# Selective gated scan layer followed by product-key expert feed-forward with normalisations

A Trainium2 kernel in raw Bass, and a series of changes to it. Each change is traced through the code, then its result is given.

The first phase transposes and projects eight chunks of 512 tokens on the tensor engine, forms decay and input terms on the scalar engine, runs a scan on the vector engine and adds the gated output projection back into `x1`. A normalisation phase follows, after which a software-pipelined loop over m handles 256 tokens per step: similarity scores, top-8 selection over 20 candidate sums, packed sorting words, one-hot scatter matmuls copied out into `pn`, Gelu expert activations in `gl`, and a final normalised store. Each engine has its own instruction stream, and all but the sync engine have their own loop over m from 0 to NS, where NS is 16 and NCH is 8. Named semaphores order everything, and each `wait` names a running count such as `m * 2 + 2`; a value of 0 or less makes `wait` return without waiting. PSUM is cut by hand into eight banks, and most of the loop's SBUF buffers hold one or two steps' worth of data.

## The inputs

The reference program's inputs, by name, type and shape:

~~~text
L0_attn_x: float32 [4, 1024, 128]
L0_attn_W_in: float32 [128, 128]
L0_attn_W_select: float32 [128, 128]
L0_attn_W_gate: float32 [128, 128]
L0_attn_W_out: float32 [128, 128]
L0_attn_W_delta: float32 [128, 128]
L0_attn_log_a: float32 [128]
L0_ffn_gamma: float32 [128]
L0_ffn_beta: float32 [128]
L0_ffn_w_q: float32 [2048, 128]
L0_ffn_keys: float32 [8, 32, 2, 128]
L0_ffn_key_in: float32 [1024, 128]
L0_ffn_key_out: float32 [1024, 128]
~~~

## The kernel

This version passes the check below.

~~~python
from contextlib import ExitStack
import concourse.bass as bass
from concourse import mybir
ALU = mybir.AluOpType
ACT = mybir.ActivationFunctionType
AX_X = mybir.AxisListType.X
F32 = mybir.dt.float32
F16 = mybir.dt.float16
U16 = mybir.dt.uint16
U32 = mybir.dt.uint32
I32 = mybir.dt.int32
P = 128
LN_EPS = 1e-5
BN_EPS = 1e-5
W_SCALE = 2.0 ** 14
RANK = 4096.0
CODE_BASE = 128
def seqffn_kernel(nc, x, w_in, w_select, w_gate, w_out, w_delta, log_a, gamma, beta, w_q, keys,
                  key_in, key_out, out):
    B, S, D = x.shape
    H, NK, _, KD = keys.shape
    NE = NK * NK
    TOPK = 8
    T = B * S // P
    CH = 4
    CW = CH * P
    NCH = T // CH
    GR = 4
    NG = NCH // GR
    ROW_CH = S // CW
    ROWS = 2 * H
    RH = 2 * H
    NCAND = 20
    SL = H * TOPK
    NS = T // 2
    SW = 2 * P
    NI, NJ = 64, 16
    JR = NJ // 2
    assert D == P and KD == P and NK == 32 and H == 8 and NE == NI * NJ and GR % ROW_CH == 0
    x_v = x.rearrange("b (n p e) d -> p (b n) e d", p=P, e=2)
    out_v = out.rearrange("b (n p e) d -> p (b n) e d", p=P, e=2)
    with ExitStack() as ctx:
        def sb(name, shape, dt=F32):
            return ctx.enter_context(nc.sbuf_tensor(name, shape, dt))
        def sem(name):
            return ctx.enter_context(nc.semaphore(name))
        psum = ctx.enter_context(nc.psum_tensor("psum", [P, 8 * 512], F32))
        def bank(i):
            return psum[:, i * 512:(i + 1) * 512]
        ident = sb("ident", [P, P])
        ident16 = sb("ident16", [P, P], F16)
        iota_i = sb("iota_i", [P, NI + NJ, 2], I32)
        iota = sb("iota", [P, NI + NJ, 2], F16)
        eps = sb("eps", [P, 1])
        cols = sb("cols", [P, 3])
        a_base = sb("a_base", [P, 1])
        neg_a = sb("neg_a", [P, 1])
        nat = sb("nat", [P, 17, P])
        trn = sb("trn", [P, 17, P])
        ko = sb("ko", [P, NJ, P])
        msim = sb("msim", [P, ROWS * NK])
        wq = sb("wq", [P, ROWS, P])
        arena = sb("arena", [P, 24576])
        xT, absd, ex1, lnd, relu, sp, decay, tin, sel, gate, states, outg = (
            arena[:, i * GR * CW:(i + 1) * GR * CW].rearrange("p (k w) -> p k w", k=GR) for i in range(12))
        st1 = sb("st1", [P, T, 6])
        mv1 = sb("mv1", [P, T, 2])
        rstd1 = sb("rstd1", [P, T])
        x1 = sb("x1", [P, T, P])
        x1T = sb("x1T", [P, T * P])
        bst = sb("bst", [P, NCH, 6])
        bmv = sb("bmv", [P, 2])
        bsd = sb("bsd", [P, 1])
        bsc = sb("bsc", [P, 2])
        xn = sb("xn", [P, 2, P])
        sims = sb("sims", [P, 2, ROWS, NK])
        vals = sb("vals", [P, 2, RH, TOPK])
        idx = sb("idx", [P, 2, RH, TOPK], U32)
        ixf = sb("ixf", [P, RH, TOPK])
        iyf = sb("iyf", [P, RH, TOPK])
        cand = sb("cand", [P, RH, NCAND])
        code = sb("code", [P, RH, NCAND])
        top = sb("top", [P, RH, TOPK])
        dif = sb("dif", [P, RH, NCAND])
        ex = sb("ex", [P, RH * NCAND])
        above = sb("above", [P, RH, NCAND])
        sgn = sb("sgn", [P, RH * NCAND])
        words = sb("words", [P, 2, RH, NCAND])
        picked = sb("picked", [P, 2, RH, TOPK])
        exk = sb("exk", [P, RH, TOPK])
        zsum = sb("zsum", [P, RH])
        zinv = sb("zinv", [P, RH])
        wk = sb("wk", [P, RH, TOPK])
        codes = sb("codes", [P, 2, 2 * SL], U16)
        lists = sb("lists", [P, 4, 2 * SL], F16)
        listsT = sb("listsT", [P, 4, P], F16)
        XW, YW = P * NI // 2, P * NJ // 2
        hots = arena[:, 0:XW + 3 * YW].bitcast(F16)
        hotx = hots[:, 0:2 * XW].rearrange("p (g i s) -> p g i s", i=NI, s=2)
        hoty = hots[:, 2 * XW:2 * XW + 2 * YW].rearrange("p (g j s) -> p g j s", j=NJ, s=2)
        hotw = hots[:, 2 * XW + 2 * YW:].rearrange("p (w g j s) -> p w g j s", w=2, j=NJ, s=2)
        AW = NJ * P
        at_pn = XW + 3 * YW
        pn = arena[:, at_pn:at_pn + 2 * AW].rearrange("p (u j w) -> p u j w", u=2, j=NJ)
        at_gl = at_pn + 2 * AW
        gl = arena[:, at_gl:at_gl + 4 * AW].rearrange("p (u j w) -> p u j w", u=4, j=NJ)
        zf = nat[:, 0:CH, :]
        st2 = sb("st2", [P, CH, 6])
        mv2 = sb("mv2", [P, CH, 2])
        rstd2 = sb("rstd2", [P, CH])
        nmr2 = sb("nmr2", [P, CH])
        outb = nat[:, CH:2 * CH, :]
        words16 = words[:, :, :, :].rearrange("p w h c -> p w (h c)").bitcast(U16).rearrange(
            "p w (c s) -> p w c s", s=2)
        picked16 = picked[:, :, :, :].rearrange("p w h k -> p w (h k)").bitcast(U16).rearrange(
            "p w (k s) -> p w k s", s=2)
        ex16 = ex[:, :].bitcast(U16).rearrange("p (c s) -> p s c", s=2)
        exk16 = exk[:, :, :].rearrange("p h k -> p (h k)").bitcast(U16).rearrange(
            "p (k s) -> p s k", s=2)
        b_xT, b_delta, b_in, b_sel, b_gate = bank(0), (bank(1), bank(2)), bank(3), bank(4), bank(5)
        b_y1 = (bank(6), bank(7))
        b_w, b_m = (bank(7), bank(6), bank(0), bank(1), bank(2)), bank(0)
        b_x1T = tuple(bank(1 + i) for i in range(GR))
        b_sim, b_p, b_g = (bank(0), bank(1)), 2, (bank(4), bank(5))
        b_lists = bank(7)[:, 0:256].bitcast(F16)
        y2 = psum[:, 6 * 512:8 * 512].rearrange("p (e w) -> p e w", e=2)[:, :, 256:512].rearrange(
            "p e (m d) -> p e m d", m=2)
        names = """iota_done ld_w ld_wout ld_keys ld_rest ld_x0 ld_x1 ld_x2 ld_x3 ld_x4 ld_x5 ld_x6 ld_x7 c_ident c_iota
            c_misc w_trn w_evac m_mm m_evac c_cols c_nega
            xT_mm xT_evac z_delta z_in z_sel z_gate abs_done relu_done e_done ln_done sp_raw sp_done decay_done
            tin_done sel_done gate_done upd_done scan_done gated y1_mm x1_sum st1_done mv1_done sd1 rstd1_done
            nrm x1T_mm x1T_evac bst_done bmv_done bsd_done bsd_inv bsc_half bsc_mu bsc_done
            xn_done sim_mm sims_ready vals_done idx_done ixf_done cand_done top_done dif_done ex_done
            lo_done code_done dt_done sgn_done hi_done picked_done exk_done codes_done z_done zinv_done
            wk_done whi_done wlo_done conv_done lists_mm lists_evac hoty_done hot_done
            p_mm p_evac g_mm gelu_done a_done a_tail y2_mm zf_done st2_done mv2_done sd2 rstd2_done nmr2_done
            out_done stored""".split()
        s = {n: sem(n) for n in names}
        W_GROUPS = ((0, 4), (4, 5), (5, 9), (9, 13), (13, 17))
        block = ctx.enter_context(nc.Block())
        def wait(eng, name, value):
            if value <= 0:
                return
            eng.wait_ge(s[name], value)
        def by_parity(cols):
            return cols.rearrange("d (m p e) -> d m e p", p=P, e=2)
        @block.sync
        def _(sp_eng):
            for c in range(NCH):
                sp_eng.dma_start(x1[:, c * CH:(c + 1) * CH, :].rearrange("p (m e) d -> p m e d", e=2),
                                 x_v[:, 2 * c:2 * c + 2]).then_inc(s[f"ld_x{c}"], 16)
                if c == 0:
                    for n, w in enumerate((w_delta, w_in, w_select, w_gate)):
                        sp_eng.dma_start(nat[:, n, :], w).then_inc(s["ld_w"], 16)
            for g in range(2):
                sp_eng.dma_start(nat[:, 5 + 2 * g:7 + 2 * g, :],
                                 keys[4 * g:4 * g + 4].rearrange("h k p d -> (h k) p d")).then_inc(s["ld_keys"], 16)
            for b in range(2):
                half = slice(64 * b, 64 * b + 64)
                sp_eng.dma_start(nat[half, 9:17, :],
                                 key_in.rearrange("(i c b) d -> b i c d", c=JR, b=2)[b]).then_inc(s["ld_keys"], 16)
                sp_eng.dma_start(ko[half, :, :],
                                 key_out.rearrange("(i j) d -> i j d", j=NJ)).then_inc(s["ld_keys"], 16)
            sp_eng.dma_start(wq[:, :, :], w_q.rearrange("(r k) d -> k r d", k=P)).then_inc(s["ld_keys"], 16)
            for q in range(NCH):
                wait(sp_eng, "out_done", q + 1)
                sp_eng.dma_start(out_v[:, 2 * q:2 * q + 2],
                                 outb.rearrange("p (m e) d -> p m e d", e=2)).then_inc(s["stored"], 16)
            sp_eng.wait_ge(s["stored"], 16 * NCH)
        @block.gpsimd
        def _(pool):
            pool.memset(ident[:, :], 0.0)
            pool.memset(ident16[:, :], 0.0)
            pool.memset(eps[:, :], LN_EPS).then_inc(s["c_misc"], 1)
            pool.wait_ge(s["c_misc"], 1)
            for m in (ident, ident16):
                pool.affine_select(out=m[:, :], in_=m[:, :], compare_op=ALU.not_equal, fill=1.0, base=0,
                                   pattern=[[-1, P]], channel_multiplier=1).then_inc(s["c_ident"], 1)
            pool.iota(iota_i[:, 0:NI], pattern=[[NJ, NI], [0, 2]], base=0, channel_multiplier=0)
            pool.iota(iota_i[:, NI:], pattern=[[1, NJ], [0, 2]], base=0, channel_multiplier=0).then_inc(s["c_iota"], 1)
            def update(g, k):
                c = g * GR + k
                wait(pool, "tin_done", c + 1)
                wait(pool, "sel_done", c + 1)
                pool.tensor_tensor(tin[:, k], tin[:, k], sel[:, k], ALU.mult).then_inc(s["upd_done"], 1)
            def gate_out(g, k):
                c = g * GR + k
                wait(pool, "scan_done", c + 1)
                wait(pool, "gate_done", c + 1)
                wait(pool, "y1_mm", c + 1 - GR)
                pool.tensor_tensor(outg[:, k], states[:, k], gate[:, k], ALU.mult).then_inc(s["gated"], 1)
            for g in range(NG):
                for k in range(GR if g else 0):
                    gate_out(g - 1, k)
                for k in range(GR):
                    update(g, k)
            for k in range(GR):
                gate_out(NG - 1, k)
            def candidate_sums(m):
                wait(pool, "vals_done", m * 2 + 2)
                wait(pool, "top_done", m)
                wait(pool, "dt_done", m)
                vx, vy = vals[:, 0], vals[:, 1]
                pool.tensor_tensor(cand[:, :, 0:8], vx[:, :, 0:1].to_broadcast([P, RH, 8]), vy, ALU.add)
                pool.tensor_tensor(cand[:, :, 8:12], vx[:, :, 1:2].to_broadcast([P, RH, 4]), vy[:, :, 0:4], ALU.add)
                pool.tensor_tensor(cand[:, :, 12:16].rearrange("p h (a b) -> p h a b", a=2),
                                   vx[:, :, 2:4].unsqueeze(3).to_broadcast([P, RH, 2, 2]),
                                   vy[:, :, 0:2].unsqueeze(2).to_broadcast([P, RH, 2, 2]), ALU.add)
                pool.tensor_tensor(cand[:, :, 16:20], vx[:, :, 4:8], vy[:, :, 0:1].to_broadcast([P, RH, 4]),
                                   ALU.add).then_inc(s["cand_done"], 1)
                wait(pool, "cand_done", m + 1)
                wait(pool, "ex_done", m)
                pool.tensor_tensor(dif[:, :, :], cand[:, :, :], cand[:, :, 0:1].to_broadcast([P, RH, NCAND]),
                                   ALU.subtract).then_inc(s["dif_done"], 1)
            def candidate_codes(m):
                wait(pool, "idx_done", m * 2 + 2)
                pool.tensor_copy(iyf[:, :, :], idx[:, 1])
                pool.tensor_scalar(ixf[:, :, :], idx[:, 0], float(CODE_BASE), float(NK), ALU.add, ALU.mult).then_inc(
                    s["ixf_done"], 1)
                wait(pool, "ixf_done", m + 1)
                wait(pool, "hi_done", m)
                iy = iyf[:, :, :]
                pool.tensor_tensor(code[:, :, 0:8], ixf[:, :, 0:1].to_broadcast([P, RH, 8]), iy, ALU.add)
                pool.tensor_tensor(code[:, :, 8:12], ixf[:, :, 1:2].to_broadcast([P, RH, 4]), iy[:, :, 0:4], ALU.add)
                pool.tensor_tensor(code[:, :, 12:16].rearrange("p h (a b) -> p h a b", a=2),
                                   ixf[:, :, 2:4].unsqueeze(3).to_broadcast([P, RH, 2, 2]),
                                   iy[:, :, 0:2].unsqueeze(2).to_broadcast([P, RH, 2, 2]), ALU.add)
                pool.tensor_tensor(code[:, :, 16:20], ixf[:, :, 4:8], iy[:, :, 0:1].to_broadcast([P, RH, 4]),
                                   ALU.add).then_inc(s["code_done"], 1)
            def over_eighth(m):
                wait(pool, "top_done", m + 1)
                wait(pool, "sgn_done", m)
                pool.tensor_tensor(above[:, :, :], cand[:, :, :], top[:, :, 7:8].to_broadcast([P, RH, NCAND]),
                                   ALU.subtract).then_inc(s["dt_done"], 1)
            def halves(m):
                wait(pool, "lists_mm", m)
                wait(pool, "wk_done", m + 1)
                flat = wk[:, :, :].rearrange("p h k -> p (h k)")
                pool.tensor_copy(lists[:, 2, :], flat).then_inc(s["whi_done"], 1)
                wait(pool, "whi_done", m + 1)
                pool.tensor_tensor(lists[:, 3, :], flat, lists[:, 2, :], ALU.subtract).then_inc(s["wlo_done"], 1)
            def weigh(m):
                wait(pool, "p_evac", m * 2 + 2)
                wait(pool, "gelu_done", (m // 2 + 1) * JR)
                for r in range(4):
                    js = slice(4 * r, 4 * r + 4)
                    pool.tensor_tensor(gl[:, m % 4, js], pn[:, m % 2, js], gl[:, m % 4, js],
                                       ALU.mult).then_inc(s["a_done"], 1)
            for m in range(NS + 1):
                if m < NS:
                    candidate_sums(m)
                if m >= 1:
                    halves(m - 1)
                if m >= 2:
                    weigh(m - 2)
                if m < NS:
                    candidate_codes(m)
                    over_eighth(m)
        @block.scalar
        def _(act):
            act.dma_start(cols[:, 0:1], log_a.rearrange("(d o) -> d o", o=1)).then_inc(s["ld_rest"], 16)
            act.dma_start(cols[:, 1:2], gamma.rearrange("(d o) -> d o", o=1)).then_inc(s["ld_rest"], 16)
            act.dma_start(cols[:, 2:3], beta.rearrange("(d o) -> d o", o=1)).then_inc(s["ld_rest"], 16)
            act.dma_start(nat[:, 4, :], w_out).then_inc(s["ld_wout"], 16)
            def weights_out(g):
                lo, hi = W_GROUPS[g]
                act.wait_ge(s["w_trn"], g + 1)
                act.activation(trn[:, lo:hi, :], b_w[g][:, 0:(hi - lo) * P], ACT.Copy).then_inc(s["w_evac"], 1)
            weights_out(0)
            act.wait_ge(s["ld_rest"], 48)
            act.activation(a_base[:, :], cols[:, 0:1], ACT.Sigmoid).then_inc(s["c_cols"], 1)
            act.wait_ge(s["c_cols"], 1)
            act.mul(neg_a[:, :], a_base[:, :], -1.0).then_inc(s["c_nega"], 1)
            def group(g):
                for k in range(GR):
                    c = g * GR + k
                    wait(act, "z_delta", c + 1)
                    wait(act, "e_done", c + 1 - GR)
                    act.activation(absd[:, k], b_delta[k % 2], ACT.Abs).then_inc(s["abs_done"], 1)
                    wait(act, "z_in", c + 1)
                    wait(act, "scan_done", c + 1 - GR)
                    act.activation(tin[:, k], b_in, ACT.Tanh).then_inc(s["tin_done"], 1)
                    wait(act, "abs_done", c + 1)
                    wait(act, "ln_done", c + 1 - GR)
                    act.activation(ex1[:, k], absd[:, k], ACT.Exp, scale=-1.0).then_inc(s["e_done"], 1)
                for k in range(GR):
                    c = g * GR + k
                    wait(act, "e_done", c + 1)
                    wait(act, "sp_raw", c + 1 - GR)
                    act.activation(lnd[:, k], ex1[:, k], ACT.Ln, bias=1.0).then_inc(s["ln_done"], 1)
                if g == 0:
                    weights_out(1)
                for k in range(GR):
                    c = g * GR + k
                    wait(act, "z_sel", c + 1)
                    wait(act, "upd_done", c + 1 - GR)
                    act.activation(sel[:, k], b_sel, ACT.Sigmoid).then_inc(s["sel_done"], 1)
                    wait(act, "z_gate", c + 1)
                    wait(act, "gated", c + 1 - GR)
                    act.activation(gate[:, k], b_gate, ACT.Sigmoid).then_inc(s["gate_done"], 1)
                for k in range(GR):
                    c = g * GR + k
                    wait(act, "sp_done", c + 1)
                    wait(act, "scan_done", c + 1 - GR)
                    act.activation(decay[:, k], sp[:, k], ACT.Exp, scale=neg_a[:, 0:1]).then_inc(s["decay_done"], 1)
            act.wait_ge(s["c_nega"], 1)
            for g in range(NG):
                group(g)
            for g in range(2, 5):
                weights_out(g)
            act.wait_ge(s["mv1_done"], 6)
            act.wait_ge(s["c_misc"], 1)
            act.activation(rstd1[:, :], mv1[:, :, 1], ACT.Sqrt, bias=eps[:, 0:1]).then_inc(s["sd1"], 1)
            act.wait_ge(s["m_mm"], 1)
            act.activation(msim[:, :], b_m, ACT.Copy).then_inc(s["m_evac"], 1)
            for c in range(NCH):
                wait(act, "x1T_mm", c + 1)
                act.activation(x1T[:, c * CW:(c + 1) * CW], b_x1T[c % GR], ACT.Copy).then_inc(s["x1T_evac"], 1)
            act.wait_ge(s["bmv_done"], 1)
            act.activation(bsd[:, :], bmv[:, 1:2], ACT.Sqrt, bias=eps[:, 0:1]).then_inc(s["bsd_done"], 1)
            act.wait_ge(s["bsc_done"], 1)
            act.wait_ge(s["x1T_evac"], NCH)
            def normed(m):
                wait(act, "sim_mm", m * 2)
                act.activation(xn[:, :, :].rearrange("d t (g e) -> d t g e", e=2),
                               x1T[:, m * SW:(m + 1) * SW].rearrange("d (e t g) -> d t g e", e=2, t=2),
                               ACT.Identity, bias=bsc[:, 1:2], scale=bsc[:, 0:1]).then_inc(s["xn_done"], 1)
            def sims_out(m):
                for t in range(2):
                    wait(act, "sim_mm", m * 2 + (t + 1))
                    wait(act, "idx_done", m * 2 - 1 + t)
                    act.activation(sims[:, t].rearrange("p r k -> p (r k)"), b_sim[t], ACT.Copy).then_inc(
                        s["sims_ready"], 1)
            def exps(m):
                wait(act, "dif_done", m + 1)
                wait(act, "lo_done", m)
                act.activation(ex[:, :], dif[:, :, :].rearrange("p h c -> p (h c)"), ACT.Exp).then_inc(s["ex_done"], 1)
            def low_halves(m):
                wait(act, "ex_done", m + 1)
                wait(act, "picked_done", m)
                act.activation(words16[:, :, :, 0], ex16, ACT.Copy).then_inc(s["lo_done"], 1)
            def signs(m):
                wait(act, "dt_done", m + 1)
                wait(act, "hi_done", m)
                act.activation(sgn[:, :], above[:, :, :].rearrange("p h c -> p (h c)"), ACT.Sign).then_inc(s["sgn_done"], 1)
            def convert(m):
                wait(act, "codes_done", m + 1)
                wait(act, "lists_mm", m)
                act.activation(lists[:, 0:2, :], codes[:, :, :], ACT.Copy).then_inc(s["conv_done"], 1)
            def lists_out(m):
                wait(act, "lists_mm", m + 1)
                wait(act, "hot_done", m * 2)
                act.activation(listsT[:, :, :].rearrange("p f t -> p (f t)"), b_lists, ACT.Copy).then_inc(s["lists_evac"], 1)
            def p_out(m, hf):
                wait(act, "p_mm", m * 2 + hf + 1)
                if hf == 0:
                    wait(act, "a_done", (m - 1) * 4)
                src = psum[:, b_p * 512:(b_p + 2) * 512].rearrange("p (t g j) -> p t g j", t=2, j=NJ)
                dst = pn[:, m % 2].rearrange("p j (t g) -> p t g j", t=2)[:, :, 32 * hf:32 * hf + 32]
                act.activation(dst, src, ACT.Copy, scale=1.0 / W_SCALE).then_inc(s["p_evac"], 1)
            def gelus(q):
                wait(act, "y2_mm", q * 2 - 2)
                for r in range(JR):
                    wait(act, "g_mm", q * JR + (r + 1))
                    act.activation(gl[:, (2 * q) % 4:(2 * q) % 4 + 2, 2 * r:2 * r + 2, :].rearrange("p m j w -> p j m w"),
                                   b_g[r % 2].rearrange("p (j m w) -> p j m w", j=2, m=2), ACT.Gelu).then_inc(
                                       s["gelu_done"], 1)
            def spread2(q):
                wait(act, "mv2_done", q + 1)
                wait(act, "nmr2_done", q)
                wait(act, "out_done", q)
                act.activation(rstd2[:, :], mv2[:, :, 1], ACT.Sqrt, bias=eps[:, 0:1]).then_inc(s["sd2"], 1)
            def norm_out(q):
                wait(act, "nmr2_done", q + 1)
                wait(act, "stored", q * 16)
                for t in range(CH):
                    end = act.activation(outb[:, t, :], zf[:, t, :], ACT.Identity, bias=nmr2[:, t:t + 1],
                                         scale=rstd2[:, t:t + 1])
                end.then_inc(s["out_done"], 1)
            normed(0)
            sims_out(0)
            normed(1)
            for m in range(NS + 1):
                if m >= 1:
                    signs(m - 1)
                if m >= 2:
                    p_out(m - 2, 1)
                if 2 <= m + 1 < NS:
                    normed(m + 1)
                if m < NS:
                    exps(m)
                if m >= 1:
                    convert(m - 1)
                if m < NS:
                    low_halves(m)
                if m >= 1:
                    lists_out(m - 1)
                if m % 2 and m < NS:
                    gelus(m // 2)
                if m + 1 < NS:
                    sims_out(m + 1)
                if m >= 4 and m % 2 == 0:
                    spread2(m // 2 - 2)
                    norm_out(m // 2 - 2)
                if m >= 1:
                    p_out(m - 1, 0)
            p_out(NS - 1, 1)
            spread2(NCH - 1)
            norm_out(NCH - 1)
        @block.vector
        def _(dve):
            dve.wait_ge(s["c_iota"], 1)
            dve.tensor_copy(iota[:, :, :], iota_i[:, :, :]).then_inc(s["iota_done"], 1)
            def evac_x(g, k):
                c = g * GR + k
                wait(dve, "xT_mm", c + 1)
                wait(dve, "z_gate", c + 1 - GR)
                dve.tensor_copy(by_parity(xT[:, k]), b_xT.rearrange("d (m e p) -> d m e p", m=2, e=2)).then_inc(
                    s["xT_evac"], 1)
            def positive_part(g, k):
                c = g * GR + k
                wait(dve, "abs_done", c + 1)
                wait(dve, "sp_raw", c + 1 - GR)
                dve.tensor_scalar(relu[:, k], b_delta[k % 2], 0.0, None, ALU.max).then_inc(s["relu_done"], 1)
            def softplus(g, k):
                c = g * GR + k
                wait(dve, "ln_done", c + 1)
                wait(dve, "relu_done", c + 1)
                wait(dve, "decay_done", c + 1 - GR)
                dve.tensor_tensor(sp[:, k], relu[:, k], lnd[:, k], ALU.add).then_inc(s["sp_raw"], 1)
                wait(dve, "sp_raw", c + 1)
                dve.tensor_scalar(sp[:, k], sp[:, k], 1e-4, None, ALU.max).then_inc(s["sp_done"], 1)
            def scan(g, k):
                c = g * GR + k
                wait(dve, "upd_done", c + 1)
                wait(dve, "decay_done", c + 1)
                wait(dve, "gated", c + 1 - GR)
                wait(dve, "scan_done", c)
                dve.tensor_tensor_scan(states[:, k], decay[:, k], tin[:, k],
                                       0.0 if k % ROW_CH == 0 else states[:, k - 1, CW - 1:CW],
                                       ALU.mult, ALU.add).then_inc(s["scan_done"], 1)
            def add_y(g, k):
                c = g * GR + k
                wait(dve, "y1_mm", c + 1)
                mine = x1[:, c * CH:(c + 1) * CH, :]
                dve.tensor_tensor(mine, b_y1[k % 2].rearrange("p (t d) -> p t d", t=CH), mine, ALU.add).then_inc(s["x1_sum"], 1)
                wait(dve, "x1_sum", c + 1)
                for t in range(CH):
                    dve.bn_stats(st1[:, c * CH + t, :], x1[:, c * CH + t, :]).then_inc(s["st1_done"], 1)
            evac_x(0, 0)
            for g in range(NG):
                for k in range(GR):
                    if k + 1 < GR:
                        evac_x(g, k + 1)
                    if g > 0:
                        scan(g - 1, k)
                    positive_part(g, k)
                for k in range(GR):
                    softplus(g, k)
                if g > 0:
                    for k in range(GR):
                        add_y(g - 1, k)
                if g + 1 < NG:
                    evac_x(g + 1, 0)
            for k in range(GR):
                scan(NG - 1, k)
            for k in range(GR):
                add_y(NG - 1, k)
            dve.wait_ge(s["st1_done"], T)
            dve.tensor_tensor(mv1[:, :, 0], st1[:, :, 1], st1[:, :, 4], ALU.add).then_inc(s["mv1_done"], 1)
            dve.tensor_tensor(mv1[:, :, 1], st1[:, :, 1], st1[:, :, 4], ALU.subtract).then_inc(s["mv1_done"], 1)
            dve.tensor_tensor(rstd1[:, :], st1[:, :, 2], st1[:, :, 5], ALU.add).then_inc(s["mv1_done"], 1)
            dve.wait_ge(s["mv1_done"], 3)
            dve.tensor_scalar(mv1[:, :, 0], mv1[:, :, 0], 0.5, None, ALU.mult).then_inc(s["mv1_done"], 1)
            dve.scalar_tensor_tensor(out=mv1[:, :, 1], in0=mv1[:, :, 1], scalar=0.25, in1=mv1[:, :, 1],
                                     op0=ALU.mult, op1=ALU.mult).then_inc(s["mv1_done"], 1)
            dve.wait_ge(s["mv1_done"], 5)
            dve.scalar_tensor_tensor(out=mv1[:, :, 1], in0=rstd1[:, :], scalar=1.0 / D, in1=mv1[:, :, 1],
                                     op0=ALU.mult, op1=ALU.add).then_inc(s["mv1_done"], 1)
            dve.wait_ge(s["sd1"], 1)
            dve.reciprocal(rstd1[:, :], rstd1[:, :]).then_inc(s["rstd1_done"], 1)
            dve.wait_ge(s["rstd1_done"], 1)
            def norm_x1(c):
                for n in range(c * CH, (c + 1) * CH):
                    end = dve.tensor_scalar(x1[:, n, :], x1[:, n, :], mv1[:, n:n + 1, 0], rstd1[:, n:n + 1],
                                            ALU.subtract, ALU.mult)
                end.then_inc(s["nrm"], 1)
            def batch_stats(c):
                wait(dve, "x1T_evac", c + 1)
                dve.bn_stats(bst[:, c, :], b_x1T[c % GR]).then_inc(s["bst_done"], 1)
            for c in range(NCH):
                norm_x1(c)
                if c >= 2:
                    batch_stats(c - 2)
            batch_stats(NCH - 2)
            batch_stats(NCH - 1)
            dve.wait_ge(s["bst_done"], NCH)
            dve.bn_aggr(bmv[:, :], bst[:, :, :]).then_inc(s["bmv_done"], 1)
            dve.wait_ge(s["bsd_done"], 1)
            dve.reciprocal(bsd[:, :], bsd[:, :]).then_inc(s["bsd_inv"], 1)
            dve.wait_ge(s["bsd_inv"], 1)
            dve.tensor_tensor(bsc[:, 0:1], bsd[:, :], cols[:, 1:2], ALU.mult).then_inc(s["bsc_half"], 1)
            dve.wait_ge(s["bsc_half"], 1)
            dve.tensor_tensor(bsd[:, :], bsc[:, 0:1], bmv[:, 0:1], ALU.mult).then_inc(s["bsc_mu"], 1)
            dve.wait_ge(s["bsc_mu"], 1)
            dve.tensor_tensor(bsc[:, 1:2], cols[:, 2:3], bsd[:, :], ALU.subtract).then_inc(s["bsc_done"], 1)
            def greatest(m):
                for t in range(2):
                    wait(dve, "sims_ready", m * 2 + (t + 1))
                    for r in range(ROWS):
                        p, h = r // H, r % H
                        end = dve.max(vals[:, p, t * H + h, :], sims[:, t, r, :])
                    end.then_inc(s["vals_done"], 1)
            def indices(m):
                for t in range(2):
                    wait(dve, "vals_done", m * 2 + (t + 1))
                    for r in range(ROWS):
                        p, h = r // H, r % H
                        end = dve.max_index(idx[:, p, t * H + h, :], vals[:, p, t * H + h, :], sims[:, t, r, :])
                    end.then_inc(s["idx_done"], 1)
            def top_sums(m):
                wait(dve, "cand_done", m + 1)
                for r in range(RH):
                    end = dve.max(top[:, r, :], cand[:, r, :])
                end.then_inc(s["top_done"], 1)
            def pack(m):
                wait(dve, "code_done", m + 1)
                wait(dve, "sgn_done", m + 1)
                wait(dve, "picked_done", m)
                dve.scalar_tensor_tensor(
                    out=words16[:, :, :, 1],
                    in0=sgn[:, :].unsqueeze(1).to_broadcast([P, 2, RH * NCAND]), scalar=RANK,
                    in1=code[:, :, :].rearrange("p h c -> p (h c)").unsqueeze(1).to_broadcast([P, 2, RH * NCAND]),
                    op0=ALU.mult, op1=ALU.add).then_inc(s["hi_done"], 1)
            def pick(m):
                wait(dve, "lo_done", m + 1)
                wait(dve, "hi_done", m + 1)
                for w in range(2):
                    for r in range(RH):
                        end = dve.max(picked[:, w, r, :], words[:, w, r, :])
                end.then_inc(s["picked_done"], 1)
            def weights_and_codes(m):
                wait(dve, "conv_done", m)
                wait(dve, "picked_done", m + 1)
                dve.tensor_copy(exk16, picked16[:, :, :, 0]).then_inc(s["exk_done"], 1)
                dve.tensor_scalar(codes[:, 0, :], picked16[:, 0, :, 1], NE - NJ, None, ALU.bitwise_and)
                wait(dve, "exk_done", m + 1)
                dve.reduce_sum(zsum[:, :], exk[:, :, :], AX_X).then_inc(s["z_done"], 1)
                dve.tensor_scalar(codes[:, 1, :], picked16[:, 0, :, 1], NJ - 1, None,
                                  ALU.bitwise_and).then_inc(s["codes_done"], 1)
                wait(dve, "z_done", m + 1)
                dve.reciprocal(zinv[:, :], zsum[:, :]).then_inc(s["zinv_done"], 1)
                wait(dve, "zinv_done", m + 1)
                wait(dve, "wlo_done", m)
                dve.scalar_tensor_tensor(out=wk[:, :, :], in0=exk[:, :, :], scalar=W_SCALE,
                                         in1=zinv[:, :].unsqueeze(2).to_broadcast([P, RH, TOPK]), op0=ALU.mult,
                                         op1=ALU.mult).then_inc(s["wk_done"], 1)
            def hots_of(m, hf):
                at = slice(32 * hf, 32 * hf + 32)
                def spread(f, n):
                    v = listsT[:, f, 64 * hf:64 * hf + 64].rearrange("p (g s) -> p g s", s=2)
                    return v.unsqueeze(2).to_broadcast([P, 32, n, 2])
                wait(dve, "lists_evac", m + 1)
                dve.tensor_tensor(hoty[:, at], iota[:, NI:].unsqueeze(1).to_broadcast([P, 32, NJ, 2]),
                                  spread(1, NJ), ALU.is_equal).then_inc(s["hoty_done"], 1)
                wait(dve, "p_mm", m * 2 - 1 + hf)
                dve.tensor_tensor(hotx[:, at], iota[:, 0:NI].unsqueeze(1).to_broadcast([P, 32, NI, 2]),
                                  spread(0, NI), ALU.is_equal)
                wait(dve, "hoty_done", m * 2 + hf + 1)
                dve.tensor_tensor(hotw[:, 0, at], hoty[:, at], spread(2, NJ), ALU.mult)
                dve.tensor_tensor(hotw[:, 1, at], hoty[:, at], spread(3, NJ), ALU.mult).then_inc(s["hot_done"], 1)
            def residual(q):
                wait(dve, "out_done", q)
                wait(dve, "y2_mm", q * 2 + 2)
                dve.tensor_tensor(zf.rearrange("p (m e) d -> p m e d", e=2), y2.rearrange("p e m d -> p m e d"),
                                  x1[:, q * CH:(q + 1) * CH, :].rearrange("p (m e) d -> p m e d", e=2),
                                  ALU.add).then_inc(s["zf_done"], 1)
                wait(dve, "zf_done", q + 1)
                for t in range(CH):
                    end = dve.bn_stats(st2[:, t, :], zf[:, t, :])
                end.then_inc(s["st2_done"], 1)
                wait(dve, "st2_done", q + 1)
                for t in range(CH):
                    end = dve.bn_aggr(mv2[:, t, :], st2[:, t, :])
                end.then_inc(s["mv2_done"], 1)
            def scales(q):
                wait(dve, "sd2", q + 1)
                dve.reciprocal(rstd2[:, :], rstd2[:, :]).then_inc(s["rstd2_done"], 1)
                wait(dve, "rstd2_done", q + 1)
                dve.scalar_tensor_tensor(out=nmr2[:, :], in0=mv2[:, :, 0], scalar=-1.0, in1=rstd2[:, :],
                                         op0=ALU.mult, op1=ALU.mult).then_inc(s["nmr2_done"], 1)
            for m in range(NS + 1):
                if m < NS:
                    greatest(m)
                if m >= 1:
                    pack(m - 1)
                    pick(m - 1)
                    weights_and_codes(m - 1)
                if m < NS:
                    indices(m)
                    top_sums(m)
                if m >= 1:
                    hots_of(m - 1, 0)
                    if m >= 4 and m % 2 == 0:
                        residual(m // 2 - 2)
                    hots_of(m - 1, 1)
                    if m >= 4 and m % 2 == 0:
                        scales(m // 2 - 2)
            dve.wait_ge(s["gelu_done"], NCH * JR)
            for hf in range(2):
                dve.wait_ge(s["p_evac"], (NS - 1) * 2 + hf + 1)
                at = slice(32 * hf, 32 * hf + 32)
                a = gl[:, (NS - 1) % 4].rearrange("p j (t g) -> p j t g", t=2)[:, :, :, at]
                dve.tensor_tensor(a, pn[:, (NS - 1) % 2].rearrange("p j (t g) -> p j t g", t=2)[:, :, :, at], a,
                                  ALU.mult).then_inc(s["a_tail"], 1)
            residual(NCH - 1)
            scales(NCH - 1)
        @block.tensor
        def _(pe):
            def weights(g):
                lo, hi = W_GROUPS[g]
                for n in range(lo, hi):
                    end = pe.transpose(b_w[g][:, (n - lo) * P:(n - lo + 1) * P], nat[:, n, :], ident[:, :])
                end.then_inc(s["w_trn"], 1)
            def turn_x(g, k):
                c = g * GR + k
                wait(pe, f"ld_x{c}", 16)
                wait(pe, "xT_evac", c)
                for t in range(CH):
                    end = pe.transpose(b_xT[:, t * P:(t + 1) * P], x1[:, c * CH + t, :], ident[:, :])
                end.then_inc(s["xT_mm"], 1)
            def project(g, k, which):
                c = g * GR + k
                wait(pe, "xT_evac", c + 1)
                for n in which:
                    to, done, used, uses = (
                        (b_delta[k % 2], "z_delta", "relu_done", c - 1), (b_in, "z_in", "tin_done", c),
                        (b_sel, "z_sel", "sel_done", c), (b_gate, "z_gate", "gate_done", c))[n]
                    wait(pe, used, uses)
                    pe.matmul(to, trn[:, n, :], xT[:, k], start=True, stop=True).then_inc(s[done], 1)
            def project_out(g, k):
                c = g * GR + k
                wait(pe, "gated", c + 1)
                wait(pe, "x1_sum", c - 1)
                for t in range(CH):
                    end = pe.matmul(b_y1[k % 2][:, t * P:(t + 1) * P], by_parity(outg[:, k])[:, t // 2, t % 2],
                                    trn[:, 4, :], start=True, stop=True)
                end.then_inc(s["y1_mm"], 1)
            pe.wait_ge(s["c_ident"], 2)
            turn_x(0, 0)
            pe.wait_ge(s["ld_w"], 64)
            weights(0)
            pe.wait_ge(s["w_evac"], 1)
            for g in range(NG):
                for k in range(GR):
                    if k + 1 < GR:
                        turn_x(g, k + 1)
                    project(g, k, (0, 1))
                if g == 0:
                    pe.wait_ge(s["ld_wout"], 16)
                    weights(1)
                else:
                    pe.wait_ge(s["w_evac"], 2)
                    for k in range(2):
                        project_out(g - 1, k)
                for k in range(GR):
                    project(g, k, (2, 3))
                if g + 1 < NG:
                    turn_x(g + 1, 0)
                for k in range(2, GR if g else 0):
                    project_out(g - 1, k)
            pe.wait_ge(s["ld_keys"], 16 * 7)
            pe.wait_ge(s["relu_done"], NCH)
            for g in range(2, 5):
                weights(g)
            for k in range(GR):
                project_out(NG - 1, k)
            pe.wait_ge(s["w_evac"], 5)
            for r in range(ROWS):
                p, h = r // H, r % H
                end = pe.matmul(b_m[:, r * NK:(r + 1) * NK], wq[:, r, :],
                                trn[:, 5 + 2 * (h // 4) + p, (h % 4) * NK:(h % 4 + 1) * NK], start=True, stop=True)
            end.then_inc(s["m_mm"], 1)
            for c in range(NCH):
                wait(pe, "nrm", c + 1)
                wait(pe, "bst_done", c + 1 - GR)
                for t in range(CH):
                    end = pe.transpose(b_x1T[c % GR][:, t * P:(t + 1) * P], x1[:, c * CH + t, :], ident[:, :])
                end.then_inc(s["x1T_mm"], 1)
            pe.wait_ge(s["m_evac"], 1)
            pe.wait_ge(s["x1T_evac"], NCH)
            def scores(m):
                wait(pe, "xn_done", m + 1)
                for t in range(2):
                    wait(pe, "sims_ready", m * 2 - 1 + t)
                    pe.matmul(b_sim[t], xn[:, t], msim[:, :], start=True, stop=True).then_inc(s["sim_mm"], 1)
            def lists_turned(m):
                wait(pe, "conv_done", m + 1)
                wait(pe, "wlo_done", m + 1)
                wait(pe, "lists_evac", m)
                for f in range(4):
                    end = pe.transpose(b_lists[:, f * P:(f + 1) * P], lists[:, f, :], ident16[:, :])
                end.then_inc(s["lists_mm"], 1)
            def scatter(m, hf):
                wait(pe, "p_evac", m * 2 + hf)
                wait(pe, "hot_done", m * 2 + (hf + 1))
                for k in range(32):
                    g = 32 * hf + k
                    for e in range(2):
                        for tile in range(2):
                            rows = slice(64 * tile, 64 * tile + 64)
                            at = (b_p + tile) * 512 + NJ * k
                            for part in range(2):
                                end = pe.matmul(psum[64 * e:64 * e + 64, at:at + NJ], hotx[rows, g, :, e],
                                                hotw[rows, part, g, :, e], start=(part == 0), stop=(part == 1))
                end.then_inc(s["p_mm"], 1)
            def experts_in(q):
                tokens = x1T[:, q * CW:(q + 1) * CW].rearrange("d (m e p) -> d e m p", m=2, e=2)
                for r in range(JR):
                    wait(pe, "gelu_done", q * JR + r - 1)
                    for b in range(2):
                        for e in range(2):
                            end = pe.matmul(b_g[r % 2][64 * e:64 * e + 64, b * SW:(b + 1) * SW],
                                            trn[:, 9 + r, 64 * b:64 * b + 64], tokens[:, e], start=True, stop=True)
                    end.then_inc(s["g_mm"], 1)
            def experts_out(m):
                wait(pe, "zf_done", m // 2)
                for j in range(NJ):
                    if m < NS - 1:
                        wait(pe, "a_done", m * 4 + j // 4 + 1)
                    else:
                        pe.wait_ge(s["a_tail"], 2)
                    for e in range(2):
                        rows = slice(64 * e, 64 * e + 64)
                        end = pe.matmul(y2[:, e, m % 2], gl[rows, m % 4, j, :], ko[rows, j, :], start=(j == 0),
                                        stop=(j == NJ - 1))
                end.then_inc(s["y2_mm"], 1)
            scores(0)
            scores(1)
            for m in range(NS + 1):
                if m >= 3:
                    wait(pe, "lists_evac", m - 1)
                    experts_out(m - 3)
                if m >= 1:
                    lists_turned(m - 1)
                if 2 <= m + 1 < NS:
                    scores(m + 1)
                if m % 2 and m < NS:
                    experts_in(m // 2)
                if m >= 1:
                    scatter(m - 1, 0)
                    scatter(m - 1, 1)
            wait(pe, "lists_evac", NS)
            experts_out(NS - 2)
            experts_out(NS - 1)
_INS = ['L0_attn_x', 'L0_attn_W_in', 'L0_attn_W_select', 'L0_attn_W_gate', 'L0_attn_W_out', 'L0_attn_W_delta',
        'L0_attn_log_a', 'L0_ffn_gamma', 'L0_ffn_beta', 'L0_ffn_w_q', 'L0_ffn_keys', 'L0_ffn_key_in',
        'L0_ffn_key_out']
def kernel(**inputs):
    import numpy as _np
    import concourse.bacc as _bacc
    from concourse import mybir as _mybir
    from concourse.bass_utils import run_bass_kernel_spmd as _run
    nc = _bacc.Bacc("TRN2", target_bir_lowering=False, num_devices=1)
    arrays, args = {}, []
    for name in _INS:
        a = _np.ascontiguousarray(inputs[name])
        arrays[f"in_{name}_dram"] = a
        args.append(nc.dram_tensor(f"in_{name}_dram", a.shape, _mybir.dt.from_np(a.dtype), kind="ExternalInput").ap())
    shape = inputs['L0_attn_x'].shape
    args.append(nc.dram_tensor("out_0_dram", shape, _mybir.dt.float32, kind="ExternalOutput").ap())
    seqffn_kernel(nc, *args)
    r = _run(nc, [arrays], core_ids=[0])
    return r.results[0]["out_0_dram"]
~~~

## The check

Each version is built for the chip and then run in the instruction-level simulator with its race detector on. The run must end, and the outputs must be finite and agree with the reference within bounds. A version can fail by a data race (a PSUM bank conflict among them), a semaphore race, a deadlock, NaN or inf, wrong values, a read of memory that it has not written, or a refusal by the build. The simulator fills memory that was never written with NaN and refuses most reads of bytes that still belong to an earlier tile.

## Change 1, to the kernel above

~~~diff
--- before.py
+++ after.py
@@ -73,7 +73,7 @@
         bsd = sb("bsd", [P, 1])
         bsc = sb("bsc", [P, 2])
         xn = sb("xn", [P, 2, P])
-        sims = sb("sims", [P, 2, ROWS, NK])
+        sims = sb("sims", [P, 2, 2, ROWS, NK])
         vals = sb("vals", [P, 2, RH, TOPK])
         idx = sb("idx", [P, 2, RH, TOPK], U32)
         ixf = sb("ixf", [P, RH, TOPK])
@@ -328,8 +328,8 @@
             def sims_out(m):
                 for t in range(2):
                     wait(act, "sim_mm", m * 2 + (t + 1))
-                    wait(act, "idx_done", m * 2 - 1 + t)
-                    act.activation(sims[:, t].rearrange("p r k -> p (r k)"), b_sim[t], ACT.Copy).then_inc(
+                    wait(act, "idx_done", m * 2 - 3 + t)
+                    act.activation(sims[:, m % 2, t].rearrange("p r k -> p (r k)"), b_sim[t], ACT.Copy).then_inc(
                         s["sims_ready"], 1)
             def exps(m):
                 wait(act, "dif_done", m + 1)
@@ -355,8 +355,8 @@
                 wait(act, "p_mm", m * 2 + hf + 1)
                 if hf == 0:
                     wait(act, "a_done", (m - 1) * 4)
-                src = psum[:, b_p * 512:(b_p + 2) * 512].rearrange("p (t g j) -> p t g j", t=2, j=NJ)
-                dst = pn[:, m % 2].rearrange("p j (t g) -> p t g j", t=2)[:, :, 32 * hf:32 * hf + 32]
+                src = psum[:, b_p * 512:(b_p + 2) * 512].rearrange("p (t g j) -> p j t g", t=2, j=NJ)
+                dst = pn[:, m % 2].rearrange("p j (t g) -> p j t g", t=2)[:, :, :, 32 * hf:32 * hf + 32]
                 act.activation(dst, src, ACT.Copy, scale=1.0 / W_SCALE).then_inc(s["p_evac"], 1)
             def gelus(q):
                 wait(act, "y2_mm", q * 2 - 2)
@@ -395,15 +395,17 @@
                     low_halves(m)
                 if m >= 1:
                     lists_out(m - 1)
+                if m + 1 < NS:
+                    sims_out(m + 1)
                 if m % 2 and m < NS:
                     gelus(m // 2)
-                if m + 1 < NS:
-                    sims_out(m + 1)
                 if m >= 4 and m % 2 == 0:
                     spread2(m // 2 - 2)
-                    norm_out(m // 2 - 2)
+                if m < NS:
+                    signs(m)
                 if m >= 1:
                     p_out(m - 1, 0)
+            norm_out(NCH - 2)
             p_out(NS - 1, 1)
             spread2(NCH - 1)
             norm_out(NCH - 1)
@@ -507,16 +509,17 @@
             def greatest(m):
                 for t in range(2):
                     wait(dve, "sims_ready", m * 2 + (t + 1))
+                    wait(dve, "idx_done", m * 2 - 1 + t)
                     for r in range(ROWS):
                         p, h = r // H, r % H
-                        end = dve.max(vals[:, p, t * H + h, :], sims[:, t, r, :])
+                        end = dve.max(vals[:, p, t * H + h, :], sims[:, m % 2, t, r, :])
                     end.then_inc(s["vals_done"], 1)
             def indices(m):
                 for t in range(2):
                     wait(dve, "vals_done", m * 2 + (t + 1))
                     for r in range(ROWS):
                         p, h = r // H, r % H
-                        end = dve.max_index(idx[:, p, t * H + h, :], vals[:, p, t * H + h, :], sims[:, t, r, :])
+                        end = dve.max_index(idx[:, p, t * H + h, :], vals[:, p, t * H + h, :], sims[:, m % 2, t, r, :])
                     end.then_inc(s["idx_done"], 1)
             def top_sums(m):
                 wait(dve, "cand_done", m + 1)
@@ -736,22 +739,22 @@
                                         stop=(j == NJ - 1))
                 end.then_inc(s["y2_mm"], 1)
             scores(0)
-            scores(1)
             for m in range(NS + 1):
+                if m + 1 < NS:
+                    scores(m + 1)
                 if m >= 3:
                     wait(pe, "lists_evac", m - 1)
                     experts_out(m - 3)
                 if m >= 1:
                     lists_turned(m - 1)
-                if 2 <= m + 1 < NS:
-                    scores(m + 1)
                 if m % 2 and m < NS:
                     experts_in(m // 2)
+                if m == NS:
+                    wait(pe, "lists_evac", NS)
+                    experts_out(NS - 2)
                 if m >= 1:
                     scatter(m - 1, 0)
                     scatter(m - 1, 1)
-            wait(pe, "lists_evac", NS)
-            experts_out(NS - 2)
             experts_out(NS - 1)
 _INS = ['L0_attn_x', 'L0_attn_W_in', 'L0_attn_W_select', 'L0_attn_W_gate', 'L0_attn_W_out', 'L0_attn_W_delta',
         'L0_attn_log_a', 'L0_ffn_gamma', 'L0_ffn_beta', 'L0_ffn_w_q', 'L0_ffn_keys', 'L0_ffn_key_in',
~~~

The change double-buffers sims by m % 2, permutes p_out's axes, adds a signs(m) call, and moves the sims_out, norm_out, scores and experts_out calls. Two things are to be checked: whether sgn_done rises once per m, as pack and over_eighth count it, and whether norm_out is issued for every q, so that out_done reaches the values that spread2, residual and the stores wait for.

`signs(m)` waits for `dt_done` m + 1 and `hi_done` m, then one activation writes `sgn` and raises `sgn_done`. The diff adds `signs(m)` late in each pass with m < NS, while `signs(m - 1)` stays at the top, so every m is signed twice. Pass 0 ends with signs(0) and pass 1 begins with signs(0). Both wait only for `dt_done` 1, which `over_eighth(0)` raises before either; for `hi_done` 0 `wait` returns at once. Different steps are separated through `pack`, which waits on `sgn_done` and raises `hi_done`. Between these two writes of `sgn` no wait covers the first one's completion, so they race. The surplus count does damage too: `sgn_done` reaches 2 without signs(1), so pack(1) can read the signs of step 0.

The only `norm_out` calls left are `norm_out(NCH - 2)` and `norm_out(NCH - 1)`, behind the loop. In pass 6 `spread2(1)` and `residual(1)` wait for `out_done` 1, which nothing inside the loop raises. That is a deadlock, but it lies in pass 6, whereas the two `sgn` writes already meet in pass 1.

Verdict: it fails with a data race.

Result: the version failed with a data race.

~~~text
RaceCondition: Single-core race (core 0)
WRITE(sgn) without proper synchronization with prior op WRITE(sgn) which is Activation instruction #87, but this WRITE is only synchronized with Activation instructions through #83.
Prior Instruction I-872 : ACT Activation wait:S[dt_done]>=1 out=[dt.float32@sgn_set:[[320, 128], [1, 320]]] in=[dt.float32@above_set:[[320, 128], [1, 320]], 0, 1, 0] func=ActivationFunctionType.Sign  update:S[sgn_done]++1
Current Instruction I-874 : ACT Activation wait:S[dt_done]>=1 out=[dt.float32@sgn_set:[[320, 128], [1, 320]]] in=[dt.float32@above_set:[[320, 128], [1, 320]], 0, 1, 0] func=ActivationFunctionType.Sign  update:S[sgn_done]++1
~~~

## Change 2, to the kernel above

~~~diff
--- before.py
+++ after.py
@@ -355,8 +355,8 @@
                 wait(act, "p_mm", m * 2 + hf + 1)
                 if hf == 0:
                     wait(act, "a_done", (m - 1) * 4)
-                src = psum[:, b_p * 512:(b_p + 2) * 512].rearrange("p (t g j) -> p t g j", t=2, j=NJ)
-                dst = pn[:, m % 2].rearrange("p j (t g) -> p t g j", t=2)[:, :, 32 * hf:32 * hf + 32]
+                src = psum[:, b_p * 512:(b_p + 2) * 512].rearrange("p (t g j) -> p j t g", t=2, j=NJ)
+                dst = pn[:, m % 2].rearrange("p j (t g) -> p j t g", t=2)[:, :, :, 32 * hf:32 * hf + 32]
                 act.activation(dst, src, ACT.Copy, scale=1.0 / W_SCALE).then_inc(s["p_evac"], 1)
             def gelus(q):
                 wait(act, "y2_mm", q * 2 - 2)
~~~

The change makes p_out walk its PSUM source and its pn destination in j, t, g order in place of t, g, j order. Two things are to be checked: whether src and dst still pair the same j, t and g elements, with the slice of 32 falling on g, and whether the a_done and p_evac counts cover every pn byte that p_out writes and weigh reads.

`src` covers 1024 PSUM columns from `b_p * 512`; with t = 2 and j = 16, g counts 32. Element (t, g, j) lies at column 512t + 16g + j, where `scatter` puts it for `tile` t and k = g. `dst` splits the 128 tokens of `pn` into t = 2 and g = 64, so its element lies at 128j + 64t + g. Both views are now named `p j t g`, and the slice `32 * hf:32 * hf + 32` stands on the fourth axis, which is g. Both shapes are 128 × 16 × 2 × 32, and every value reaches the address it reached in t, g, j order.

The bytes touched are therefore unchanged. `weigh` raises `a_done` four times, so `p_out(m, 0)`, waiting for 4(m - 1), follows `weigh(m - 2)`, the last reader of `pn[:, m % 2]`; `p_out(m, 1)` is issued behind that wait. Each call raises `p_evac` once, so `weigh(m)`, waiting for 2m + 2, has both halves. `scatter(m, hf)` waits for 2m + hf, so the previous half has left banks 2 and 3 before they are rewritten.

Verdict: it passes the check.

Result: the version passed the check.

## Change 3, to the kernel above

This one passes the check and is taken as given; a later change starts from it.

~~~diff
--- before.py
+++ after.py
@@ -73,7 +73,7 @@
         bsd = sb("bsd", [P, 1])
         bsc = sb("bsc", [P, 2])
         xn = sb("xn", [P, 2, P])
-        sims = sb("sims", [P, 2, ROWS, NK])
+        sims = sb("sims", [P, 2, 2, ROWS, NK])
         vals = sb("vals", [P, 2, RH, TOPK])
         idx = sb("idx", [P, 2, RH, TOPK], U32)
         ixf = sb("ixf", [P, RH, TOPK])
@@ -328,8 +328,8 @@
             def sims_out(m):
                 for t in range(2):
                     wait(act, "sim_mm", m * 2 + (t + 1))
-                    wait(act, "idx_done", m * 2 - 1 + t)
-                    act.activation(sims[:, t].rearrange("p r k -> p (r k)"), b_sim[t], ACT.Copy).then_inc(
+                    wait(act, "idx_done", m * 2 - 3 + t)
+                    act.activation(sims[:, m % 2, t].rearrange("p r k -> p (r k)"), b_sim[t], ACT.Copy).then_inc(
                         s["sims_ready"], 1)
             def exps(m):
                 wait(act, "dif_done", m + 1)
@@ -381,8 +381,8 @@
             sims_out(0)
             normed(1)
             for m in range(NS + 1):
-                if m >= 1:
-                    signs(m - 1)
+                if m >= 5 and m % 2:
+                    norm_out(m // 2 - 2)
                 if m >= 2:
                     p_out(m - 2, 1)
                 if 2 <= m + 1 < NS:
@@ -395,15 +395,17 @@
                     low_halves(m)
                 if m >= 1:
                     lists_out(m - 1)
+                if m + 1 < NS:
+                    sims_out(m + 1)
                 if m % 2 and m < NS:
                     gelus(m // 2)
-                if m + 1 < NS:
-                    sims_out(m + 1)
                 if m >= 4 and m % 2 == 0:
                     spread2(m // 2 - 2)
-                    norm_out(m // 2 - 2)
+                if m < NS:
+                    signs(m)
                 if m >= 1:
                     p_out(m - 1, 0)
+            norm_out(NCH - 2)
             p_out(NS - 1, 1)
             spread2(NCH - 1)
             norm_out(NCH - 1)
@@ -507,16 +509,17 @@
             def greatest(m):
                 for t in range(2):
                     wait(dve, "sims_ready", m * 2 + (t + 1))
+                    wait(dve, "idx_done", m * 2 - 1 + t)
                     for r in range(ROWS):
                         p, h = r // H, r % H
-                        end = dve.max(vals[:, p, t * H + h, :], sims[:, t, r, :])
+                        end = dve.max(vals[:, p, t * H + h, :], sims[:, m % 2, t, r, :])
                     end.then_inc(s["vals_done"], 1)
             def indices(m):
                 for t in range(2):
                     wait(dve, "vals_done", m * 2 + (t + 1))
                     for r in range(ROWS):
                         p, h = r // H, r % H
-                        end = dve.max_index(idx[:, p, t * H + h, :], vals[:, p, t * H + h, :], sims[:, t, r, :])
+                        end = dve.max_index(idx[:, p, t * H + h, :], vals[:, p, t * H + h, :], sims[:, m % 2, t, r, :])
                     end.then_inc(s["idx_done"], 1)
             def top_sums(m):
                 wait(dve, "cand_done", m + 1)
@@ -736,22 +739,22 @@
                                         stop=(j == NJ - 1))
                 end.then_inc(s["y2_mm"], 1)
             scores(0)
-            scores(1)
             for m in range(NS + 1):
+                if m + 1 < NS:
+                    scores(m + 1)
                 if m >= 3:
                     wait(pe, "lists_evac", m - 1)
                     experts_out(m - 3)
                 if m >= 1:
                     lists_turned(m - 1)
-                if 2 <= m + 1 < NS:
-                    scores(m + 1)
                 if m % 2 and m < NS:
                     experts_in(m // 2)
+                if m == NS:
+                    wait(pe, "lists_evac", NS)
+                    experts_out(NS - 2)
                 if m >= 1:
                     scatter(m - 1, 0)
                     scatter(m - 1, 1)
-            wait(pe, "lists_evac", NS)
-            experts_out(NS - 2)
             experts_out(NS - 1)
 _INS = ['L0_attn_x', 'L0_attn_W_in', 'L0_attn_W_select', 'L0_attn_W_gate', 'L0_attn_W_out', 'L0_attn_W_delta',
         'L0_attn_log_a', 'L0_ffn_gamma', 'L0_ffn_beta', 'L0_ffn_w_q', 'L0_ffn_keys', 'L0_ffn_key_in',
~~~

## Change 4, to the kernel above

~~~diff
--- before.py
+++ after.py
@@ -395,15 +395,17 @@
                     low_halves(m)
                 if m >= 1:
                     lists_out(m - 1)
+                if m + 1 < NS:
+                    sims_out(m + 1)
                 if m % 2 and m < NS:
                     gelus(m // 2)
-                if m + 1 < NS:
-                    sims_out(m + 1)
                 if m >= 4 and m % 2 == 0:
                     spread2(m // 2 - 2)
-                    norm_out(m // 2 - 2)
+                if m < NS:
+                    signs(m)
                 if m >= 1:
                     p_out(m - 1, 0)
+            norm_out(NCH - 2)
             p_out(NS - 1, 1)
             spread2(NCH - 1)
             norm_out(NCH - 1)
~~~

The change moves sims_out before gelus in the scalar engine's loop, adds signs(m) late in each pass with m < NS, and replaces the loop's norm_out call with norm_out(NCH - 2) after the loop. Two things are to be checked: whether out_done reaches each count that spread2, residual and the sync engine's stores wait for, and whether sgn_done rises once per m, as pack and over_eighth count it.

`out_done` is raised only by `norm_out`, once per call. The diff removes `norm_out(m // 2 - 2)` from the loop and leaves `norm_out(NCH - 2)` and `norm_out(NCH - 1)` behind it. In pass 6 `spread2(1)` waits for `out_done` 1 and for `mv2_done` 2; the latter comes from `residual(1)`, which itself waits for `out_done` 1. The scalar engine cannot leave its loop, so no `norm_out` is ever reached and the first store waits too. This closes a deadlock in pass 6.

An earlier fault stands at `sgn`. `signs(m - 1)` still opens each pass from m = 1, and `signs(m)` is added near the end. Pass 0 thus issues signs(0), and pass 1 starts with signs(0) again. Each waits for `dt_done` 1, raised once by `over_eighth(0)` before both, and `hi_done` 0 makes `wait` return. Both activations write all of `sgn`, and no semaphore ties the second to the first one's completion, so the writes race in pass 1, five passes before the stall. The doubled `sgn_done` also reaches 2 before signs(1), letting pack(1) use the signs of step 0.

Verdict: it fails with a data race.

Result: the version failed with a data race.

~~~text
RaceCondition: Single-core race (core 0)
WRITE(sgn) without proper synchronization with prior op WRITE(sgn) which is Activation instruction #87, but this WRITE is only synchronized with Activation instructions through #83.
Prior Instruction I-874 : ACT Activation wait:S[dt_done]>=1 out=[dt.float32@sgn_set:[[320, 128], [1, 320]]] in=[dt.float32@above_set:[[320, 128], [1, 320]], 0, 1, 0] func=ActivationFunctionType.Sign  update:S[sgn_done]++1
Current Instruction I-876 : ACT Activation wait:S[dt_done]>=1 out=[dt.float32@sgn_set:[[320, 128], [1, 320]]] in=[dt.float32@above_set:[[320, 128], [1, 320]], 0, 1, 0] func=ActivationFunctionType.Sign  update:S[sgn_done]++1
~~~

## Change 5, on top of change 3

~~~diff
--- before.py
+++ after.py
@@ -355,8 +355,8 @@
                 wait(act, "p_mm", m * 2 + hf + 1)
                 if hf == 0:
                     wait(act, "a_done", (m - 1) * 4)
-                src = psum[:, b_p * 512:(b_p + 2) * 512].rearrange("p (t g j) -> p t g j", t=2, j=NJ)
-                dst = pn[:, m % 2].rearrange("p j (t g) -> p t g j", t=2)[:, :, 32 * hf:32 * hf + 32]
+                src = psum[:, b_p * 512:(b_p + 2) * 512].rearrange("p (t g j) -> p j t g", t=2, j=NJ)
+                dst = pn[:, m % 2].rearrange("p j (t g) -> p j t g", t=2)[:, :, :, 32 * hf:32 * hf + 32]
                 act.activation(dst, src, ACT.Copy, scale=1.0 / W_SCALE).then_inc(s["p_evac"], 1)
             def gelus(q):
                 wait(act, "y2_mm", q * 2 - 2)
~~~

The change reorders the free axes of p_out's activation from t, g, j to j, t, g on both the PSUM source and the pn destination. Two things are to be checked: whether the src view over both b_p banks is a legal pattern of the same shape as dst, and whether each hf half lands at the g positions of pn that weigh and the a_tail multiply read.

`src` spans PSUM columns 1024 to 2047, the two `b_p` banks. As `p j t g` its free axes step 1 for j (16 times), 512 for t (2) and 16 for g (32); those of `dst` step 128, 64 and 1 with the same counts. The largest source offset is 15 + 512 + 496 = 1023, and the largest in `pn[:, m % 2]` is 1920 + 64 + 32 + 31 = 2047, inside its 2048 columns. Dim 0 is still the 128 partitions, as the Trainium skill's SBUF page requires of an operand. The patterns are legal and equal in shape.

`scatter(m, hf)` takes g = 32hf + k and writes 16 columns at `(b_p + tile) * 512 + NJ * k`. `p_out` carries (tile, k, j) to `pn` column 128j + 64·tile + 32hf + k. `weigh(m)` reads all 128 columns of each j after `p_evac` 2m + 2, when both halves are in. The tail multiply slices `at`, the same 32 g positions, after `p_evac` (NS - 1) * 2 + hf + 1. `p_out(m - 2, 1)` precedes `p_out(m - 1, 0)` in every pass from m = 2, so each count names the half its reader takes.

Verdict: it passes the check.

Result: the version passed the check.
